# A change to a kernel

A Trainium2 kernel in raw Bass. Each change is traced through the code before it is run; then its result is given, and at the end why.

## The inputs

From the reference program:

~~~python
kernel_name = 'mk_vit_tower_d2_tok_img768_r4_172b73'
~~~

The reference program's inputs, by name, type and shape:

~~~text
x: float32 [128, 3, 64, 64]
L0_tok_ln_gamma: float32 [3840]
L0_tok_ln_beta: float32 [3840]
L0_tok_W: float32 [192, 3840]
L0_tok_b: float32 [192]
L0_attn_w_qkv: float32 [576, 192]
L0_attn_b_qkv: float32 [576]
L0_attn_w_proj: float32 [192, 192]
L0_attn_b_proj: float32 [192]
L0_ffn_gate_w: float32 [192, 4]
L0_ffn_gate_b: float32 [4]
L0_ffn_gate_center: float32 [4]
L0_ffn_w1: float32 [4, 192, 768]
L0_ffn_b1: float32 [4, 768]
L0_ffn_w2: float32 [4, 768, 192]
L0_ffn_b2: float32 [4, 192]
L1_attn_w_key: float32 [512, 192]
L1_attn_w_value: float32 [512, 192]
L1_attn_w_query: float32 [512, 192]
L1_attn_w_gate: float32 [8, 192]
L1_attn_w_out: float32 [192, 512]
L1_ffn_w_fc: float32 [192, 6144]
L1_ffn_w_proj: float32 [6144, 192]
L1_ffn_w_gate: float32 [192, 8]
~~~

## The kernel

This version passes the check below. Parts that the changes do not touch are left out, as marked.

~~~python
from contextlib import ExitStack
import concourse.bass as bass
from concourse import mybir
F32 = mybir.dt.float32
BF16 = mybir.dt.bfloat16
I32 = mybir.dt.int32
I16 = mybir.dt.int16
U32 = mybir.dt.uint32
ALU = mybir.AluOpType
ACT = mybir.ActivationFunctionType
AX = mybir.AxisListType
IMGS, CH, SIDE = 128, 3, 64
PATCH = 16
GRID = SIDE // PATCH
NTOK = GRID * GRID
TOKS = IMGS * NTOK
DIM = 192
BLK = 8
NB = SIDE // BLK
BFEAT = CH * BLK * BLK
NCHUNK = 2 * 4 * CH
HEADS, HD = 12, 16
K1 = DIM - 128
ROUND = 12582912.0
LN_EPS = 1e-5
FQ_EPS = 1.1920929e-07
BANK_HEADS = [[0, 1, 8, 9], [2, 3, 10, 11], [4, 5], [6, 7]]
HEAD_AT = [0, 4, 8, 10]
SLOT_OF = {h: HEAD_AT[r] + s for r in range(4) for s, h in enumerate(BANK_HEADS[r])}
E0, E1 = 4, 8
HID = 768
HCH = HID // 128
TILES0 = (TOKS + E0 * 127) // 128
TILES1 = (2 * TOKS + E1 * 127) // 128
NH1, DK1 = 8, 64
C_ID, C_TRI, C_ONE = 0, 128, 256
C_PA, C_PB, C_KE, C_KO = 384, 385, 386, 387
C_DEC, C_SEL = 388, 404
C_IOTA = 420
C_TILE = 428
C_P = 468
C_IOTA128 = 471
C_SEG = C_IOTA128 + 128
C_END = C_SEG + E0 * 16 + E1 * 32
def center(k):
    P, b, c = k // 12, k % 12 // 3 - 1, k % 3
    if b not in (0, 1):
        return None
    return (slice(64, 128) if P == 0 else slice(0, 64)), b * 3 + c
def build(nc, x_strips, x_blocks, tok_w, tok_w_un, tok_gb, tok_b, consts, qkv_w, qkv_b, proj_w, proj_b,
          gate0_w, gate0_b, ffn0_a, ffn0_b, ffn0_2, ffn0_b2, lin_q, lin_kT, lin_vT, lin_oT, lin_gT,
          gate1_w, ffn1_a, ffn1_b, ffn1_2, rows0, rows1, made0, made1, out):
    with ExitStack() as ctx:
        def sb(name, shape, dt=F32):
            return ctx.enter_context(nc.sbuf_tensor(name, shape, dt))
        sems = {}
        def sem(name):
            if name not in sems:
                sems[name] = ctx.enter_context(nc.semaphore(name))
            return sems[name]
        cst = sb("cst", [128, C_END])
        h = sb("h", [128, NTOK, DIM])
        xn = sb("xn", [128, NTOK, DIM])
        xT0 = sb("xT0", [128, TOKS])
        xT1 = sb("xT1", [128, TOKS])
        arena = sb("arena", [128, 33024])
        stat = sb("stat", [128, 512])
        def view(off, shape, dt=F32, parts=slice(0, 128)):
            words = 1
            for n in shape:
                words *= n
            if dt in (BF16, I16):
                words //= 2
            v = arena[parts, off:off + words]
            if dt != F32:
                v = v.bitcast(dt)
            if len(shape) == 2:
                v = v.rearrange("p (a b) -> p a b", a=shape[0])
            if len(shape) == 3:
                v = v.rearrange("p (a b c) -> p a b c", a=shape[0], b=shape[1])
            if len(shape) == 4:
                v = v.rearrange("p (a b c d) -> p a b c d", a=shape[0], b=shape[1], c=shape[2])
            return v
        ident = cst[:, C_ID:C_ID + 128]
        ones = cst[:, C_ONE:C_ONE + 128]
        mask_a, mask_b = cst[:, C_PA:C_PA + 1], cst[:, C_PB:C_PB + 1]
        mask_ke, mask_ko = cst[:, C_KE:C_KE + 1], cst[:, C_KO:C_KO + 1]
        at = 0
# ... lines 89 to 110 left out
        low = sb("low", [128, DIM])
        identb_sb = sb("identb", [128, 128], BF16)
        pbc = sb("pbc", [128, 2, DIM])
        F1 = dict(n=1, E=E1, sel=2, tiles=TILES1, rows=K1, w1a=view(0, [E1 * HID]), w1b=view(E1 * HID, [E1 * HID]),
                  w2=view(2 * E1 * HID, [E1 * HCH * DIM]), seg=C_SEG + E0 * 16, src=rows1, made=made1, func=ACT.Gelu_apprx_tanh)
        f0_at = 2 * E1 * HID + E1 * HCH * DIM
        F0 = dict(n=0, E=E0, sel=1, tiles=TILES0, rows=K1 + 1, w1a=view(f0_at, [E0 * HID]), w1b=view(f0_at + E0 * HID, [E0 * HID]),
                  w2=view(f0_at + 2 * E0 * HID, [E0 * HCH * DIM]), seg=C_SEG, src=rows0, made=made0, func=ACT.Gelu)
        b2_row = view(f0_at + 2 * E0 * HID + E0 * HCH * DIM, [E0 * DIM], parts=slice(0, 1))
        gate_w0 = [sb("gate0_w0", [128, E0]), sb("gate1_w0", [128, E1])]
        gate_w1 = [sb("gate0_w1", [K1 + 1, E0]), sb("gate1_w1", [K1, E1])]
        gate_c = sb("gate_c", [K1 + 1, E0])
        rt = sb("rt", [128, 1664])
        from_i = sb("from_i", [128, 40], I32)
        to_i = sb("to_i", [128, 40], I32)
        iota_bf = sb("iota_bf", [128, 128], BF16)
        te_i = sb("te_i", [1, 2, 40], I32)
        pk = sb("pk", [128, 2, NTOK])
        xnf = xn[:].rearrange("p a b -> p (a b)")
        hg = xnf[:, 0:2 * HID].rearrange("p (a b) -> p a b", a=2)
        hT = xnf[:, 2 * HID:4 * HID].rearrange("p (a b) -> p a b", a=2)
        sT0, sT1 = xT0[:, 0:256], xT1[:, 0:256]
        sx = xT0[:, 256:256 + 4 * DIM].rearrange("p (a b) -> p a b", a=4)
        yo = xT0[:, 1024:1024 + 4 * DIM].rearrange("p (a b) -> p a b", a=4)
        got = [xn[:], view(0, [NTOK, DIM])]
        place = xT0[:].bitcast(BF16).rearrange("p (c r) -> p c r", r=128)
        at = f0_at
        wqn = view(at, [4, DIM]); at += 4 * DIM
        wkT0 = view(at, [512]); at += 512
        wkT1 = view(at, [512]); at += 512
# ... lines 141 to 151 left out
        Bo = view(at, [DIM]); at += DIM
        PT = view(at, [TOKS]); at += TOKS
        ltmp = view(at, [64]); at += 64
        def steps_of(eng, tiles, step):
            turns = (tiles - 8) // 4
            for k in range(4):
                step(k, k, 0)
            with eng.Fori(1, 1 + turns) as j:
                for u in range(4):
                    step(4 * j + u, u, j)
            for k in range(4 + 4 * turns, tiles):
                step(k, k % 4, k // 4)
        def in_tile(F):
            per = 16 * F["sel"]
            return xT1[:, 512:512 + per * F["tiles"]].bitcast(BF16).rearrange("p (c a k) -> p c a k", c=per, a=2)
        def at_least(eng, s, value):
            if not isinstance(value, int) or value > 0:
                eng.wait_ge(s, value)
        kk0 = view(0, [64, 64]); kk1 = view(4096, [64, 64])
        q0 = view(8192, [TOKS]); q1 = view(10240, [TOKS])
        S = view(12288, [16, HEADS * 16])
# ... lines 173 to 184 left out
        ps = ctx.enter_context(nc.psum_tensor("ps", [128, 8, 512], F32))
        half_ps = [ps[:, b:b + 3, :].rearrange("p a b -> p (a b)") for b in (0, 5)]
        block = ctx.enter_context(nc.Block())
        def tiles_of(i):
            todo = []
            for k in range(NCHUNK):
                P, b = k // 12, k % 12 // 3 - 1
                strip = i + P
                rows = slice(64, 128) if strip == 0 else slice(0, 64) if strip == GRID else slice(0, 128)
                for j in range(GRID):
                    if 0 <= 2 * j + b < NB:
                        todo.append((k, rows, strip % GRID, 2 * j + b, j))
            return todo
        def tok_ps(t):
            i, j = t // GRID, t % GRID
            return ps[:, 4 * (i % 2) + j, 0:DIM]
        @block.sync
        def _(sp):
# ... lines 203 to 220 left out
            sp.dma_start(proj_b_row[:], proj_b).then_inc(sem("bproj_in"), 16)
            sp.dma_start(gate_w0[0][:], gate0_w[0:128, :]).then_inc(sem("gate_in"), 16)
            sp.dma_start(gate_w1[0][:], gate0_w[128:DIM + 1, :]).then_inc(sem("gate_in"), 16)
            sp.dma_start(gate_c[K1:K1 + 1, :], gate0_b).then_inc(sem("gate_in"), 16)
            sp.dma_start(gate_w0[1][:], gate1_w[0:128, :]).then_inc(sem("gate_in"), 16)
            sp.dma_start(gate_w1[1][:], gate1_w[128:DIM, :]).then_inc(sem("gate_in"), 16)
            for m in range(16):
                if m >= 4:
                    sp.wait_ge(sem("blk_read"), m - 3)
                sp.dma_start(blkbuf[:, m % 4], x_blocks[:, 4 * m:4 * m + 4, :]).then_inc(sem(f"blk_in{m % 4}"), 16)
            def rows_out(F):
                for i in range(4):
                    sp.wait_ge(sem("xn_ready"), 4 * (1 + 2 * F["n"]) + i + 1)
                    sp.dma_start(F["src"].rearrange("(b t) c -> b t c", t=NTOK)[:, 4 * i:4 * i + 4, :],
                                 xn[:, 4 * i:4 * i + 4, :]).then_inc(sem(f"rows_out{F['n']}"), 16)
            def outputs_in(F):
                n = F["n"]
                for u in range(4):
                    sp.wait_ge(sem(f"y_st{n}{u}"), 16 * ((F["tiles"] + 3 - u) // 4))
                for s in range(F["sel"]):
                    made = F["made"][TOKS * s:TOKS * s + TOKS, :].rearrange("(b t) c -> b t c", t=NTOK)
                    for i in range(4):
                        sp.dma_start(got[s][:, 4 * i:4 * i + 4, :], made[:, 4 * i:4 * i + 4, :]).then_inc(sem(f"back{n}_{4 * s + i}"), 16)
            sp.wait_ge(sem("wTr_ready"), 4)
            sp.dma_start(F0["w1a"], ffn0_a).then_inc(sem("ffn_in0"), 16)
            sp.dma_start(F0["w1b"][0:K1 + 1], ffn0_b).then_inc(sem("ffn_in0"), 16)
            sp.dma_start(F0["w2"], ffn0_2).then_inc(sem("ffn_in0"), 16)
            sp.dma_start(b2_row, ffn0_b2).then_inc(sem("ffn_in0"), 16)
            rows_out(F0)
            for e in range(0, E1, 2):
                a, b = e * HID, (e + 2) * HID
                sp.dma_start(F1["w1a"][:, a:b], ffn1_a[:, a:b]).then_inc(sem("ffn_in1"), 16)
                sp.dma_start(F1["w1b"][0:K1, a:b], ffn1_b[:, a:b]).then_inc(sem("ffn_in1"), 16)
                a, b = e * HCH * DIM, (e + 2) * HCH * DIM
                sp.dma_start(F1["w2"][:, a:b], ffn1_2[:, a:b]).then_inc(sem("ffn_in1"), 16)
            sp.wait_ge(sem("b_ps0"), TILES0)
            for dst, src in ((wqn, lin_q), (wkT0, lin_kT[0:128]), (wkT1[0:K1], lin_kT[128:DIM]), (wvT0, lin_vT[0:128]),
                             (wvT1[0:K1], lin_vT[128:DIM]), (woT, lin_oT), (wgT0, lin_gT[0:128]), (wgT1[0:K1], lin_gT[128:DIM])):
                sp.dma_start(dst, src).then_inc(sem("lin_in"), 16)
            outputs_in(F0)
            rows_out(F1)
            outputs_in(F1)
            sp.wait_ge(sem("h_final"), 1)
            sp.dma_start(out, h[:]).then_inc(sem("out_done"), 16)
            sp.wait_ge(sem("out_done"), 16)
        @block.gpsimd
        def _(pool):
            steps = [0]
            def link(ins):
                steps[0] += 1
                ins.then_inc(sem("pool_step"), 1)
                pool.wait_ge(sem("pool_step"), steps[0])
            pool.memset(xT1[K1:K1 + 1, :], 1.0).then_inc(sem("ones_row"), 1)
            pool.wait_ge(sem("ones_row"), 1)
            pool.memset(wnat[64:128, 4, :], 0.0).then_inc(sem("wnat_set"), 1)
            pool.wait_ge(sem("wnat_set"), 1)
            link(pool.memset(grid, 0.0))
            pool.memset(grid[:, :, :, 0:6:3], float(BFEAT // 2)).then_inc(sem("grid_set"), 1)
# ... lines 279 to 293 left out
            for s in (sum_g, sum_b):
                link(pool.tensor_tensor(s[:, 0:3, :], s[:, 0:3, :], s[:, 3:6, :], ALU.add))
                link(pool.tensor_tensor(s[:, 0, :], s[:, 0, :], s[:, 1, :], ALU.add))
                pool.tensor_tensor(s[:, 0, :], s[:, 0, :], s[:, 2, :], ALU.add).then_inc(sem("w_sums"), 1)
            def exchange(F):
                n, N = F["n"], F["tiles"]
                def load(k):
                    pool.indirect_dma_start(sx[:, k % 4], None, F["src"],
                                            bass.IndirectOffsetOnAxis(from_i[:, k:k + 1], 0)).then_inc(sem(f"sx_in{n}{k % 4}"), 16)
                pool.wait_ge(sem(f"rows_out{n}"), 64)
                pool.wait_ge(sem(f"places{n}"), 1)
                for k in range(4):
                    load(k)
                pool.wait_ge(sem(f"x_ps{n}"), 1)
                load(4)
                for k in range(N):
                    pool.wait_ge(sem(f"y_out{n}"), k + 1)
                    pool.indirect_dma_start(F["made"], bass.IndirectOffsetOnAxis(to_i[:, k:k + 1], 0), yo[:, k % 4],
                                            None).then_inc(sem(f"y_st{n}{k % 4}"), 16)
                    if k + 5 < N:
                        pool.wait_ge(sem(f"x_ps{n}"), k + 2)
                        load(k + 5)
            exchange(F0)
            pool.wait_ge(sem("xn_ready"), 12)
            pool.tensor_tensor(h[:], h[:], xn[:], ALU.add).then_inc(sem("h_plus_xn"), 1)
            exchange(F1)
        @block.scalar
        def _(act):
# ... lines 322 to 328 left out
            def transposed(stage):
                for i in range(4):
                    act.wait_ge(sem("xT_ps"), 4 * stage + i + 1)
                    act.activation(xT0[:].rearrange("p (b t) -> p b t", t=NTOK)[:, :, 4 * i:4 * i + 4],
                                   ps[:, 2 * (i % 2), :].rearrange("p (j b) -> p b j", j=4),
                                   ACT.Copy).then_inc(sem("xT0_ready"), 1)
# ... lines 335 to 364 left out
            def powers(part):
                act.wait_ge(sem("q_ready"), part + 1)
                act.activation(half_ps[part].bitcast(I32), qf[:, 1536 * part:1536 * part + 1536], ACT.Copy,
                               scale=-8388608.0, bias=157.0 * 8388608.0).then_inc(sem("power_ready"), 1)
            def guess(part):
                act.wait_ge(sem("exp_int"), part + 1)
                act.activation(half_ps[part], Em[:, 1536 * part:1536 * part + 1536], ACT.Ln, scale=2.0 ** -30).then_inc(sem("ln_out"), 1)
                act.wait_ge(sem("ln_out"), part + 1)
                act.activation(half_ps[part], half_ps[part], ACT.Exp, scale=-1.0).then_inc(sem("guess"), 1)
# ... lines 374 to 387 left out
            act.activation(aq[:, 8:16].rearrange("p a b -> p (a b)"), o1[:, 8:16].rearrange("p a b -> p (a b)"), ACT.Relu,
                           bias=stat[:, 9:10]).then_inc(sem("aq_act"), 1)
            act.wait_ge(sem("scalars"), 3)
            half = pp[:, 8:16].rearrange("p a b -> p (a b)")
            act.activation(half, half, ACT.Identity, bias=stat[:, 10:11], scale=stat[:, 7:8]).then_inc(sem("pp_rounded"), 1)
            act.wait_ge(sem("pp_rounded"), 1)
            act.activation(half, half, ACT.Relu, bias=stat[:, 9:10]).then_inc(sem("pp_act"), 1)
            def gelus(F):
                n, N = F["n"], F["tiles"]
                def step(k, u, fourth_k):
                    u = u % 2
                    at_least(act, sem(f"t_ps{n}"), 2 * k - 2)
                    for half in range(2):
                        act.wait_ge(sem(f"a_ps{n}"), 2 * k + half + 1)
                        act.activation(hg[:, u, 384 * half:384 * half + 384], ps[:, 1 + 2 * u + half, 0:384],
                                       F["func"]).then_inc(sem(f"g_out{n}"), 1)
                act.wait_ge(sem(f"rows_out{n}"), 64)
                steps_of(act, N, step)
            transposed(1)
            gelus(F0)
# ... lines 408 to 414 left out
            act.wait_ge(sem("soft_in"), 1)
            act.activation(rt[:, 128:256], rt[:, 128:256], ACT.Exp).then_inc(sem("soft_exp"), 1)
            gelus(F1)
        @block.tensor
        def _(pe):
            def transposes(stage, i, banks):
                pe.wait_ge(sem("xn_ready"), 4 * stage + i + 1)
                if i >= 2:
                    pe.wait_ge(sem("xT0_ready"), 4 * stage + i - 1)
                    pe.wait_ge(sem("xT1_ready"), 4 * stage + i - 1)
                for j in range(4):
                    pe.transpose(ps[:, 2 * (i % 2), 128 * j:128 * j + 128], xn[:, 4 * i + j, 0:128], ident)
                for j in range(4):
                    mm = pe.transpose(ps[0:K1, 2 * (i % 2) + 1, 128 * j:128 * j + 128], xn[:, 4 * i + j, 128:DIM], ident)
                mm.then_inc(sem("xT_ps"), 1)
            def spread(n):
                pe.wait_ge(sem("mm_ready"), n + 1)
                pe.transpose(ps[0:2, 7, 384:512], stat[:, 0:2], ident).then_inc(sem("mmT_ps"), 1)
                pe.wait_ge(sem("mm_diag"), n + 1)
                pe.matmul(ps[:, 6, 384:386], ones[0:2, :], stat[0:2, 4:6], start=True, stop=True).then_inc(sem("mm_ps"), 1)
# ... lines 435 to 477 left out
            def bank_free(m):
                pe.wait_ge(sem("qk_act"), sum(x % 3 != 1 for x in range(m + 1)))
                if m:
                    pe.wait_ge(sem("k_dve"), sum(x % 3 != 0 for x in range(m + 1)))
# ... lines 482 to 517 left out
            for tq in range(4):
                pe.wait_ge(sem("wTr_ready"), tq + 1)
                for tt in range(4):
                    T = 4 * tq + tt
# ... lines 522 to 559 left out
            def router(F):
                n, E = F["n"], F["E"]
                pe.wait_ge(sem("gate_in"), 80)
                if n == 0:
                    pe.wait_ge(sem("gate_bias"), 1)
                x0 = xT0[:].rearrange("p (b t) -> p b t", t=NTOK)
                x1 = xT1[0:F["rows"]].rearrange("p (b t) -> p b t", t=NTOK)
                def logits(i):
                    pe.wait_ge(sem("xT0_ready"), 4 * (1 + 2 * n) + i + 1)
                    pe.wait_ge(sem("xT1_ready"), 4 * (1 + 2 * n) + i + 1)
                    for t in range(4 * i, 4 * i + 4):
                        pe.matmul(ps[:, 4, E * t:E * t + E], x0[:, :, t], gate_w0[n][:], start=True, stop=False)
                        mm = pe.matmul(ps[:, 4, E * t:E * t + E], x1[:, :, t], gate_w1[n][:], start=False, stop=True)
                    return mm
                for i in range(4):
                    transposes(1 + 2 * n, i, 0)
                    if i:
                        logits(i - 1)
                mm = logits(3)
                mm.then_inc(sem("rt_ps"), 1)
                pe.wait_ge(sem("chosen"), n + 1)
                cols = E * 16 * F["sel"]
                oh = rt[:, 512:512 + cols]
                pe.matmul(ps[:, 5, 0:cols], cst[:, C_TRI:C_TRI + 128], oh, start=True, stop=True)
                pe.matmul(ps[:, 6, 0:cols], ones, oh, start=True, stop=True).then_inc(sem("rank_ps"), 1)
                pe.wait_ge(sem(f"hot{n}"), 1)
                for c in range(16 * F["sel"]):
                    mm = pe.matmul(ps[:, 7, 0:2 * F["tiles"]], place[:, c, :], in_tile(F)[:, c].rearrange("p a k -> p (a k)"),
                                   start=(c == 0), stop=(c == 16 * F["sel"] - 1))
                mm.then_inc(sem("inverse_ps"), 1)
            def experts(F):
                n, N, rows = F["n"], F["tiles"], F["rows"]
                def turn(k, u, fourth_k):
                    pe.wait_ge(sem(f"sx_in{n}{u}"), 16 * fourth_k + 16)
                    at_least(pe, sem(f"x_out{n}"), k)
                    pe.transpose(ps[:, 0, 0:128], sx[:, u, 0:128], ident)
                    pe.transpose(ps[0:K1, 0, 128:256], sx[:, u, 128:DIM], ident).then_inc(sem(f"x_ps{n}"), 1)
                def up(k, u, half, e):
                    if half == 0:
                        pe.wait_ge(sem(f"x_out{n}"), k + 1)
                    at_least(pe, sem(f"g_out{n}"), 2 * k - 3 + half)
                    o = ps[:, 1 + 2 * u + half, 0:384]
                    pe.matmul(o, sT0[:, 128 * u:128 * u + 128], F["w1a"][:, bass.ds(e + 384 * half, 384)], start=True, stop=False)
                    pe.matmul(o, sT1[0:rows, 128 * u:128 * u + 128], F["w1b"][0:rows, bass.ds(e + 384 * half, 384)],
                              start=False, stop=True).then_inc(sem(f"a_ps{n}"), 1)
                def offset(k, which):
                    return pe.value_load(te_i[0:1, which, bass.ds(k, 1)], min_val=0,
                                         max_val=(F["E"] - 1) * (HID, HCH * DIM)[which])
                def step(k, u4, fourth_k):
                    fixed = isinstance(k, int)
                    u = u4 % 2
                    if not fixed or k + 1 < N:
                        e = offset(k + 1, 0)
                    e2 = offset(k, 1)
                    if not fixed or k + 2 < N:
                        turn(k + 2, (u4 + 2) % 4, fourth_k + u4 // 2)
                    if not fixed or k + 1 < N:
                        up(k + 1, 1 - u, 0, e)
                    pe.wait_ge(sem(f"g_out{n}"), 2 * k + 2)
                    for half in range(2):
                        at_least(pe, sem(f"t_out{n}"), 2 * k - 1 + half)
                        for c in range(3):
                            mm = pe.transpose(ps[:, 5 + half, 128 * c:128 * c + 128],
                                              hg[:, u, 384 * half + 128 * c:384 * half + 128 * c + 128], ident)
                        mm.then_inc(sem(f"t_ps{n}"), 1)
                    if not fixed or k + 1 < N:
                        up(k + 1, 1 - u, 1, e)
                    pe.wait_ge(sem(f"t_out{n}"), 2 * k + 2)
                    at_least(pe, sem(f"y_out{n}"), k)
                    if n == 0:
                        pe.matmul(ps[:, 7, 0:DIM], ones[0:1, :], b2_row[:, bass.ds(pe.snap(e2 // HCH), DIM)], start=True, stop=False)
                    for c in range(HCH):
                        mm = pe.matmul(ps[:, 7, 0:DIM], hT[:, u, 128 * c:128 * c + 128], F["w2"][:, bass.ds(e2 + DIM * c, DIM)],
                                       start=(n == 1 and c == 0), stop=(c == HCH - 1))
                    mm.then_inc(sem(f"b_ps{n}"), 1)
                pe.wait_ge(sem(f"tiles_ready{n}"), 1)
                pe.wait_ge(sem(f"ffn_in{n}"), 64 if n == 0 else 16 * 3 * E1 // 2)
                turn(0, 0, 0)
                turn(1, 1, 0)
                e = offset(0, 0)
                up(0, 0, 0, e)
                up(0, 0, 1, e)
                steps_of(pe, N, step)
            router(F0)
            experts(F0)
# ... lines 645 to 678 left out
        def _(dve):
            steps = [0]
            def link(ins):
                steps[0] += 1
                ins.then_inc(sem("dve_step"), 1)
                dve.wait_ge(sem("dve_step"), steps[0])
            def rsqrt(y, v, a, b):
                link(dve.tensor_scalar(a.bitcast(U32), v.bitcast(U32), 1, None, ALU.logical_shift_right))
                link(dve.tensor_scalar(y.bitcast(I32), a.bitcast(I32), -1.0, float(0x5F3759DF), ALU.mult, ALU.add))
                for _ in range(4):
                    link(dve.scalar_tensor_tensor(a, y, -0.5, y, ALU.mult, ALU.mult))
                    link(dve.tensor_tensor(b, a, v, ALU.mult))
                    link(dve.scalar_tensor_tensor(y, b, 1.5, y, ALU.add, ALU.mult))
# ... lines 692 to 708 left out
            def ln_stats(start, end):
                for t in range(start, end):
                    ins = dve.bn_stats(st[:, t], h[:, t, :])
                return ins
# ... lines 713 to 725 left out
            def transposed(stage):
                for i in range(4):
                    dve.wait_ge(sem("xT_ps"), 4 * stage + i + 1)
                    dve.tensor_copy(xT1[0:K1].rearrange("p (b t) -> p b t", t=NTOK)[:, :, 4 * i:4 * i + 4],
                                    ps[0:K1, 2 * (i % 2) + 1, :].rearrange("p (j b) -> p b j", j=4)
                                    ).then_inc(sem("xT1_ready"), 1)
# ... lines 732 to 791 left out
                def scale_error():
                    link(dve.tensor_scalar(whi.bitcast(U32), wsc.bitcast(U32), 0xFFFFF000, None, ALU.bitwise_and))
                    dve.tensor_tensor(wlo, wsc, whi, ALU.subtract)
                    link(dve.scalar_tensor_tensor(wer, whi, 127.5, wabs, ALU.mult, ALU.subtract))
                    link(dve.scalar_tensor_tensor(wer, wlo, 127.5, wer, ALU.mult, ALU.add))
# ... lines 797 to 884 left out
            def flat(ap):
                return ap.rearrange("p a b -> p (a b)")
            def rows(ap):
                return ap.rearrange("p (a b) -> p a b", b=16)
            rmax, rsum = stat[:, 288:480], view(24576, [192])
            part_of = [(slice(1536 * x, 1536 * x + 1536), slice(96 * x, 96 * x + 96)) for x in range(2)]
            def across(ap, part):
                return ap[:, part_of[part][1]].unsqueeze(2).to_broadcast([128, 96, 16])
            def quotients(part):
                c, b = part_of[part]
                link(dve.tensor_reduce(rmax[:, b], rows(lev[:, c]), AX.X, ALU.max))
                link(dve.tensor_scalar(rmax[:, b], rmax[:, b], 15.0, None, ALU.min))
                link(dve.scalar_tensor_tensor(rows(nd[:, c]), rows(lev[:, c]), 15.0, across(rmax, part), ALU.min, ALU.subtract))
                dve.tensor_scalar(qf[:, c], nd[:, c], inv_x0, 0.46875, ALU.mult, ALU.subtract).then_inc(sem("q_ready"), 1)
                dve.wait_ge(sem("q_ready"), part + 1)
            def exponentials(part):
                c, b = part_of[part]
                link(dve.scalar_tensor_tensor(rr[:, c], qf[:, c], neg_x0, nd[:, c], ALU.mult, ALU.add))
                link(dve.scalar_tensor_tensor(rb[:, c], rr[:, c], bb, rr[:, c], ALU.add, ALU.mult))
                dve.wait_ge(sem("power_ready"), part + 1)
                link(dve.scalar_tensor_tensor(Ee[:, c], rb[:, c], cc, half_ps[part], ALU.add, ALU.mult))
                link(dve.tensor_scalar(Ee[:, c], Ee[:, c], 0.0, None, ALU.max))
                dve.tensor_scalar(Em[:, c], Ee[:, c], 1.0, None, ALU.max).then_inc(sem("exp_int"), 1)
                link(dve.tensor_reduce(rsum[:, b], rows(Ee[:, c]), AX.X, ALU.add))
            def weights(part):
                c, b = part_of[part]
                R = rho[:, c]
                dve.wait_ge(sem("exp_int"), part + 1)
                dve.wait_ge(sem("guess"), part + 1)
                link(dve.scalar_tensor_tensor(rb[:, c], Em[:, c], 2.0 ** -30, half_ps[part], ALU.mult, ALU.mult))
                link(dve.scalar_tensor_tensor(R, rb[:, c], 2.0, half_ps[part], ALU.subtract, ALU.mult))
                link(dve.scalar_tensor_tensor(rows(R), rows(R), -2.0 ** -30, across(rsum, part), ALU.mult, ALU.mult))
                link(dve.tensor_scalar(R, R, 8388608.0, 8388608.0, ALU.add, ALU.subtract))
                link(dve.tensor_scalar(R, R, 4 / 3, None, ALU.mult))
                link(dve.tensor_scalar(R.bitcast(U32), R.bitcast(U32), 0x7F800000, 0x7F800000, ALU.bitwise_and, ALU.bitwise_xor))
                dve.scalar_tensor_tensor(Em[:, c], Ee[:, c], 0.0, R, ALU.is_gt, ALU.mult).then_inc(sem("weights"), 1)
            def turned_weights(part):
                for tq in range(2 * part, 2 * part + 2):
                    quarter = slice(48 * tq, 48 * tq + 48)
                    dve.transpose(flat(wTr[:, quarter, :]),
                                  wx[:, quarter].rearrange("p a b c -> p (a b c)")).then_inc(sem("wTr_ready"), 1)
# ... lines 926 to 994 left out
            def choose(oh, p, idx, most, ge, E):
                iota = cst[:, C_IOTA:C_IOTA + E].unsqueeze(1).to_broadcast([128, NTOK, E])
                link(dve.tensor_reduce(most, p, AX.X, ALU.max))
                link(dve.tensor_tensor(ge, p, most.unsqueeze(2).to_broadcast([128, NTOK, E]), ALU.is_ge))
                link(dve.scalar_tensor_tensor(ge, ge, -8.0, iota, ALU.mult, ALU.add))
                link(dve.tensor_reduce(idx, ge, AX.X, ALU.min))
                link(dve.scalar_tensor_tensor(ge, iota, 8.0, idx.unsqueeze(2).to_broadcast([128, NTOK, E]), ALU.subtract, ALU.is_equal))
                link(dve.tensor_copy(oh.rearrange("p e t -> p t e"), ge))
            def route(F):
# ... lines 1004 to 1034 left out
                link(dve.tensor_tensor_scan(inc, cst[:, F["seg"]:F["seg"] + cols], tot, 0.0, ALU.mult, ALU.add))
# ... lines 1036 to 1060 left out
                link(dve.tensor_tensor(tk, cst[0:1, C_TILE:C_TILE + N].unsqueeze(1).to_broadcast([1, E - 1, N]),
                                       first[0:1, 1:E].unsqueeze(2).to_broadcast([1, E - 1, N]), ALU.is_ge))
                link(dve.tensor_reduce(rt[0:1, 1600:1600 + N], tk.rearrange("p e k -> p k e"), AX.X, ALU.add))
                dve.tensor_scalar(te_i[0:1, 0, 0:N], rt[0:1, 1600:1600 + N], float(HID), None, ALU.mult)
                dve.tensor_scalar(te_i[0:1, 1, 0:N], rt[0:1, 1600:1600 + N], float(HCH * DIM), None,
                                  ALU.mult).then_inc(sem(f"tiles_ready{n}"), 1)
                dump = rt[:, 1280:1280 + N]
                link(dve.tensor_scalar(dump, cst[:, C_TILE:C_TILE + N], 128.0, cst[:, C_P + 1 + n:C_P + 2 + n], ALU.mult, ALU.add))
# ... lines 1069 to 1080 left out
            def copies(F):
                n, N = F["n"], F["tiles"]
                def turned(k, u):
                    dve.wait_ge(sem(f"x_ps{n}"), k + 1)
                    at_least(dve, sem(f"a_ps{n}"), 2 * k - 2)
                    dve.tensor_copy(sT0[:, 128 * u:128 * u + 128], ps[:, 0, 0:128])
                    dve.tensor_copy(sT1[0:K1, 128 * u:128 * u + 128], ps[0:K1, 0, 128:256]).then_inc(sem(f"x_out{n}"), 1)
                def step(k, u4, fourth_k):
                    u = u4 % 2
                    if not isinstance(k, int) or k + 2 < N:
                        turned(k + 2, u)
                    at_least(dve, sem(f"b_ps{n}"), k - 1)
                    for half in range(2):
                        dve.wait_ge(sem(f"t_ps{n}"), 2 * k + half + 1)
                        dve.tensor_copy(hT[:, u, 384 * half:384 * half + 384], ps[:, 5 + half, 0:384]).then_inc(sem(f"t_out{n}"), 1)
                    dve.wait_ge(sem(f"b_ps{n}"), k + 1)
                    at_least(dve, sem(f"y_st{n}{u4}"), 16 * fourth_k)
                    dve.tensor_copy(yo[:, u4], ps[:, 7, 0:DIM]).then_inc(sem(f"y_out{n}"), 1)
                turned(0, 0)
                turned(1, 1)
                steps_of(dve, N, step)
# ... lines 1102 to 1173 left out
    seg = np.ones((E0 * 16 + E1 * 32,))
# ... lines 1175 to 1178 left out
def lay_out(inputs):
# ... lines 1180 to 1185 left out
    def tok(w):
        n = w.shape[0]
        w = w.reshape(n, 2, BLK, 2, BLK, 5, CH)
        sh = np.empty((128, 2, 4, CH, n), w.dtype)
        un = np.empty((128, 2, CH, n), w.dtype)
        for P in range(2):
            for b in range(-1, 3):
                g = {(0, 0): 1, (1, 1): 2, (0, 1): 3, (1, 0): 4}[P, int(b >= 1)]
                sh[:, P, b + 1] = w[:, :, :, (b + 1) % 2, :, g, :].transpose(1, 2, 3, 4, 0).reshape(128, CH, n)
        for b in range(2):
            un[:, b] = w[:, ::-1, :, b, :, 0, :].transpose(1, 2, 3, 4, 0).reshape(128, CH, n)
        return sh.reshape(128, NCHUNK, n), un.reshape(128, 6, n)
# ... lines 1198 to 1205 left out
    def chunked(w):
        return w.reshape(-1, 128, w.shape[-1]).transpose(1, 0, 2)
    d["gate0_w"] = np.concatenate([a["L0_ffn_gate_w"], a["L0_ffn_gate_b"][None]])
    d["gate0_b"] = a["L0_ffn_gate_center"][None]
    up = a["L0_ffn_w1"].transpose(1, 0, 2).reshape(DIM, E0 * HID)
    d["ffn0_a"], d["ffn0_b"] = up[:128], np.concatenate([up[128:], a["L0_ffn_b1"].reshape(1, -1)])
    d["ffn0_2"] = a["L0_ffn_w2"].reshape(E0, HCH, 128, DIM).transpose(2, 0, 1, 3).reshape(128, -1)
    d["ffn0_b2"] = a["L0_ffn_b2"].reshape(1, -1)
    d["lin_q"] = chunked(a["L1_attn_w_query"])
    d["lin_kT"], d["lin_vT"] = a["L1_attn_w_key"].T, a["L1_attn_w_value"].T
    d["lin_oT"] = chunked(a["L1_attn_w_out"].T)
    d["lin_gT"] = a["L1_attn_w_gate"].T
    d["gate1_w"] = a["L1_ffn_w_gate"]
    up = a["L1_ffn_w_fc"].reshape(DIM, HID, E1).transpose(0, 2, 1).reshape(DIM, E1 * HID)
    d["ffn1_a"], d["ffn1_b"] = up[:128], up[128:]
    d["ffn1_2"] = a["L1_ffn_w_proj"].reshape(HCH, 128, DIM, E1).transpose(1, 3, 0, 2).reshape(128, -1)
    return {k: np.ascontiguousarray(v) for k, v in d.items()}
def kernel(**inputs):
    import concourse.bacc as _bacc
    from concourse.bass_utils import run_bass_kernel_spmd as _run
    nc = _bacc.Bacc("TRN2", target_bir_lowering=False, num_devices=1)
    arrays = lay_out(inputs)
    args = {n: nc.dram_tensor(n, a.shape, F32, kind="ExternalInput").ap() for n, a in arrays.items()}
    args["out"] = nc.dram_tensor("out", (IMGS, NTOK, DIM), F32, kind="ExternalOutput").ap()
    for n, tiles in enumerate((TILES0, TILES1)):
        args[f"rows{n}"] = nc.dram_tensor(f"rows{n}", (TOKS, DIM), F32).ap()
        args[f"made{n}"] = nc.dram_tensor(f"made{n}", ((n + 1) * TOKS + 128 * tiles, DIM), F32).ap()
    build(nc, **args)
    r = _run(nc, [arrays], core_ids=[0])
    return r.results[0]["out"]
~~~

## The check

Each version is built for the chip and then run in the instruction-level simulator with its race detector on. The run must end, and the outputs must be finite and agree with the reference within bounds. A version can fail by a data race, a semaphore race, a deadlock, NaN or inf, wrong values, a read of memory that it has not written, or a refusal by the build. The simulator fills memory that was never written with NaN and refuses most reads of bytes that still belong to an earlier tile. The race detector takes semaphore waits and drains, with what follows from them, as order. Queue order serves between TensorE's matmuls and transposes, except in the row-tile case below; on another engine it does not order a compute instruction's write after an earlier compute instruction's read, whatever the distance. It also counts as data races, when nothing orders them, two engines on one PSUM bank and 32-partition quadrant, reads included; two matmuls from different row tiles of one tiling mode into one bank and quadrant; and two Pool instructions in which different Q7 cores both read or both write the same 16 partitions, the cores being counted from each operand's start partition. A wait on an engine's compute instruction covers its earlier compute instructions. Most reads of SBUF or PSUM bytes last written under another tensor's name are refused, padding included.

## Change 1, to the kernel above

~~~diff
--- before.py
+++ after.py
@@ -30,6 +30,8 @@
 E0, E1 = 4, 8
 HID = 768
 HCH = HID // 128
+UPW = HID + HID // 2 + HCH
+XW = 256
 TILES0 = (TOKS + E0 * 127) // 128
 TILES1 = (2 * TOKS + E1 * 127) // 128
 NH1, DK1 = 8, 64
@@ -48,8 +50,8 @@
         return None
     return (slice(64, 128) if P == 0 else slice(0, 64)), b * 3 + c
 def build(nc, x_strips, x_blocks, tok_w, tok_w_un, tok_gb, tok_b, consts, qkv_w, qkv_b, proj_w, proj_b,
-          gate0_w, gate0_b, ffn0_a, ffn0_b, ffn0_2, ffn0_b2, lin_q, lin_kT, lin_vT, lin_oT, lin_gT,
-          gate1_w, ffn1_a, ffn1_b, ffn1_2, rows0, rows1, made0, made1, out):
+          gate0_w, gate0_b, ffn0_up, ffn0_2, ffn0_b2, lin_q, lin_kT, lin_vT, lin_oT, lin_gT,
+          gate1_w, ffn1_up, ffn1_2, rows0, rows1, made0, made1, out):
     with ExitStack() as ctx:
         def sb(name, shape, dt=F32):
             return ctx.enter_context(nc.sbuf_tensor(name, shape, dt))
@@ -111,12 +113,15 @@
         low = sb("low", [128, DIM])
         identb_sb = sb("identb", [128, 128], BF16)
         pbc = sb("pbc", [128, 2, DIM])
-        F1 = dict(n=1, E=E1, sel=2, tiles=TILES1, rows=K1, w1a=view(0, [E1 * HID]), w1b=view(E1 * HID, [E1 * HID]),
-                  w2=view(2 * E1 * HID, [E1 * HCH * DIM]), seg=C_SEG + E0 * 16, src=rows1, made=made1, func=ACT.Gelu_apprx_tanh)
-        f0_at = 2 * E1 * HID + E1 * HCH * DIM
-        F0 = dict(n=0, E=E0, sel=1, tiles=TILES0, rows=K1 + 1, w1a=view(f0_at, [E0 * HID]), w1b=view(f0_at + E0 * HID, [E0 * HID]),
-                  w2=view(f0_at + 2 * E0 * HID, [E0 * HCH * DIM]), seg=C_SEG, src=rows0, made=made0, func=ACT.Gelu)
-        b2_row = view(f0_at + 2 * E0 * HID + E0 * HCH * DIM, [E0 * DIM], parts=slice(0, 1))
+        f0_at = 21504
+        F1 = dict(n=1, E=E1, sel=2, tiles=TILES1, rows=K1, up=ffn1_up, w2=view(0, [E1 * HCH * DIM]), seg=C_SEG + E0 * 16, src=rows1,
+                  made=made1)
+        F0 = dict(n=0, E=E0, sel=1, tiles=TILES0, rows=K1 + 1, up=ffn0_up, w2=view(f0_at, [E0 * HCH * DIM]), seg=C_SEG, src=rows0,
+                  made=made0)
+        b2_all = view(f0_at + E0 * HCH * DIM, [E0 * DIM])
+        up_at = f0_at + E0 * HCH * DIM + E0 * DIM
+        w_up = view(up_at, [4, UPW])
+        assert up_at + 4 * UPW <= 33024
         gate_w0 = [sb("gate0_w0", [128, E0]), sb("gate1_w0", [128, E1])]
         gate_w1 = [sb("gate0_w1", [K1 + 1, E0]), sb("gate1_w1", [K1, E1])]
         gate_c = sb("gate_c", [K1 + 1, E0])
@@ -124,17 +129,16 @@
         from_i = sb("from_i", [128, 40], I32)
         to_i = sb("to_i", [128, 40], I32)
         iota_bf = sb("iota_bf", [128, 128], BF16)
-        te_i = sb("te_i", [1, 2, 40], I32)
+        te_i = sb("te_i", [1, 3, 40], I32)
         pk = sb("pk", [128, 2, NTOK])
         xnf = xn[:].rearrange("p a b -> p (a b)")
-        hg = xnf[:, 0:2 * HID].rearrange("p (a b) -> p a b", a=2)
         hT = xnf[:, 2 * HID:4 * HID].rearrange("p (a b) -> p a b", a=2)
-        sT0, sT1 = xT0[:, 0:256], xT1[:, 0:256]
-        sx = xT0[:, 256:256 + 4 * DIM].rearrange("p (a b) -> p a b", a=4)
-        yo = xT0[:, 1024:1024 + 4 * DIM].rearrange("p (a b) -> p a b", a=4)
+        sT = xT0[:, 0:2 * XW].rearrange("p (a b) -> p a b", a=2)
+        sx = xT0[:, 2 * XW:6 * XW].rearrange("p (a b) -> p a b", a=4)
+        yo = xT1[:, 0:4 * DIM].rearrange("p (a b) -> p a b", a=4)
         got = [xn[:], view(0, [NTOK, DIM])]
         place = xT0[:].bitcast(BF16).rearrange("p (c r) -> p c r", r=128)
-        at = f0_at
+        at = E1 * HCH * DIM
         wqn = view(at, [4, DIM]); at += 4 * DIM
         wkT0 = view(at, [512]); at += 512
         wkT1 = view(at, [512]); at += 512
@@ -152,6 +156,7 @@
         Bo = view(at, [DIM]); at += DIM
         PT = view(at, [TOKS]); at += TOKS
         ltmp = view(at, [64]); at += 64
+        assert at <= f0_at
         def steps_of(eng, tiles, step):
             turns = (tiles - 8) // 4
             for k in range(4):
@@ -231,8 +236,18 @@
             def rows_out(F):
                 for i in range(4):
                     sp.wait_ge(sem("xn_ready"), 4 * (1 + 2 * F["n"]) + i + 1)
-                    sp.dma_start(F["src"].rearrange("(b t) c -> b t c", t=NTOK)[:, 4 * i:4 * i + 4, :],
-                                 xn[:, 4 * i:4 * i + 4, :]).then_inc(sem(f"rows_out{F['n']}"), 16)
+                    dst = F["src"].rearrange("(b t) c -> b t c", t=NTOK)[:, 4 * i:4 * i + 4, :]
+                    sp.dma_start(dst[:, :, 0:DIM], xn[:, 4 * i:4 * i + 4, :]).then_inc(sem(f"rows_out{F['n']}"), 16)
+                    sp.dma_start(dst[:, :, DIM:XW], xn[:, 4 * i:4 * i + 4, 128:DIM]).then_inc(sem(f"rows_out{F['n']}"), 16)
+            def up_weights(F):
+                n = F["n"]
+                sp.wait_ge(sem(f"tiles_ready{n}"), 1)
+                for k in range(F["tiles"]):
+                    if k >= 4:
+                        sp.wait_ge(sem(f"g_out{n}" if n == 0 else f"a_ps{n}"), 2 * (k - 3))
+                    e = sp.value_load(te_i[0:1, 0, k:k + 1], min_val=0, max_val=128 * (F["E"] - 1))
+                    width = UPW if n == 0 else UPW - HCH
+                    sp.dma_start(w_up[:, k % 4, 0:width], F["up"][bass.ds(e, 128), :]).then_inc(sem(f"up_in{n}{k % 4}"), 16)
             def outputs_in(F):
                 n = F["n"]
                 for u in range(4):
@@ -242,23 +257,19 @@
                     for i in range(4):
                         sp.dma_start(got[s][:, 4 * i:4 * i + 4, :], made[:, 4 * i:4 * i + 4, :]).then_inc(sem(f"back{n}_{4 * s + i}"), 16)
             sp.wait_ge(sem("wTr_ready"), 4)
-            sp.dma_start(F0["w1a"], ffn0_a).then_inc(sem("ffn_in0"), 16)
-            sp.dma_start(F0["w1b"][0:K1 + 1], ffn0_b).then_inc(sem("ffn_in0"), 16)
             sp.dma_start(F0["w2"], ffn0_2).then_inc(sem("ffn_in0"), 16)
-            sp.dma_start(b2_row, ffn0_b2).then_inc(sem("ffn_in0"), 16)
+            sp.dma_start(b2_all, ffn0_b2.to_broadcast([128, E0 * DIM])).then_inc(sem("b2_in"), 16)
             rows_out(F0)
+            up_weights(F0)
             for e in range(0, E1, 2):
-                a, b = e * HID, (e + 2) * HID
-                sp.dma_start(F1["w1a"][:, a:b], ffn1_a[:, a:b]).then_inc(sem("ffn_in1"), 16)
-                sp.dma_start(F1["w1b"][0:K1, a:b], ffn1_b[:, a:b]).then_inc(sem("ffn_in1"), 16)
                 a, b = e * HCH * DIM, (e + 2) * HCH * DIM
                 sp.dma_start(F1["w2"][:, a:b], ffn1_2[:, a:b]).then_inc(sem("ffn_in1"), 16)
-            sp.wait_ge(sem("b_ps0"), TILES0)
             for dst, src in ((wqn, lin_q), (wkT0, lin_kT[0:128]), (wkT1[0:K1], lin_kT[128:DIM]), (wvT0, lin_vT[0:128]),
                              (wvT1[0:K1], lin_vT[128:DIM]), (woT, lin_oT), (wgT0, lin_gT[0:128]), (wgT1[0:K1], lin_gT[128:DIM])):
                 sp.dma_start(dst, src).then_inc(sem("lin_in"), 16)
             outputs_in(F0)
             rows_out(F1)
+            up_weights(F1)
             outputs_in(F1)
             sp.wait_ge(sem("h_final"), 1)
             sp.dma_start(out, h[:]).then_inc(sem("out_done"), 16)
@@ -300,7 +311,7 @@
                 def load(k):
                     pool.indirect_dma_start(sx[:, k % 4], None, F["src"],
                                             bass.IndirectOffsetOnAxis(from_i[:, k:k + 1], 0)).then_inc(sem(f"sx_in{n}{k % 4}"), 16)
-                pool.wait_ge(sem(f"rows_out{n}"), 64)
+                pool.wait_ge(sem(f"rows_out{n}"), 128)
                 pool.wait_ge(sem(f"places{n}"), 1)
                 for k in range(4):
                     load(k)
@@ -394,14 +405,21 @@
             act.activation(half, half, ACT.Relu, bias=stat[:, 9:10]).then_inc(sem("pp_act"), 1)
             def gelus(F):
                 n, N = F["n"], F["tiles"]
-                def step(k, u, fourth_k):
-                    u = u % 2
-                    at_least(act, sem(f"t_ps{n}"), 2 * k - 2)
+                def step(k, u4, fourth_k):
+                    u = u4 % 2
+                    at_least(act, sem(f"b_ps{n}"), k - 1)
                     for half in range(2):
                         act.wait_ge(sem(f"a_ps{n}"), 2 * k + half + 1)
-                        act.activation(hg[:, u, 384 * half:384 * half + 384], ps[:, 1 + 2 * u + half, 0:384],
-                                       F["func"]).then_inc(sem(f"g_out{n}"), 1)
-                act.wait_ge(sem(f"rows_out{n}"), 64)
+                        if n == 0:
+                            for c in range(3):
+                                b1 = w_up[:, u4, UPW - HCH + 3 * half + c:UPW - HCH + 3 * half + c + 1]
+                                ins = act.activation(hT[:, u, 384 * half + 128 * c:384 * half + 128 * c + 128],
+                                                     ps[:, 1 + 2 * u + half, 128 * c:128 * c + 128], ACT.Gelu, bias=b1)
+                        else:
+                            ins = act.activation(hT[:, u, 384 * half:384 * half + 384], ps[:, 1 + 2 * u + half, 0:384],
+                                                 ACT.Gelu_apprx_tanh)
+                        ins.then_inc(sem(f"g_out{n}"), 1)
+                act.wait_ge(sem(f"rows_out{n}"), 128)
                 steps_of(act, N, step)
             transposed(1)
             gelus(F0)
@@ -593,52 +611,43 @@
                     pe.wait_ge(sem(f"sx_in{n}{u}"), 16 * fourth_k + 16)
                     at_least(pe, sem(f"x_out{n}"), k)
                     pe.transpose(ps[:, 0, 0:128], sx[:, u, 0:128], ident)
-                    pe.transpose(ps[0:K1, 0, 128:256], sx[:, u, 128:DIM], ident).then_inc(sem(f"x_ps{n}"), 1)
-                def up(k, u, half, e):
-                    if half == 0:
-                        pe.wait_ge(sem(f"x_out{n}"), k + 1)
-                    at_least(pe, sem(f"g_out{n}"), 2 * k - 3 + half)
-                    o = ps[:, 1 + 2 * u + half, 0:384]
-                    pe.matmul(o, sT0[:, 128 * u:128 * u + 128], F["w1a"][:, bass.ds(e + 384 * half, 384)], start=True, stop=False)
-                    pe.matmul(o, sT1[0:rows, 128 * u:128 * u + 128], F["w1b"][0:rows, bass.ds(e + 384 * half, 384)],
-                              start=False, stop=True).then_inc(sem(f"a_ps{n}"), 1)
-                def offset(k, which):
-                    return pe.value_load(te_i[0:1, which, bass.ds(k, 1)], min_val=0,
-                                         max_val=(F["E"] - 1) * (HID, HCH * DIM)[which])
+                    pe.transpose(ps[:, 0, 128:256], sx[:, u, 128:256], ident).then_inc(sem(f"x_ps{n}"), 1)
+                def up(k, u4, fourth_k):
+                    u = u4 % 2
+                    pe.wait_ge(sem(f"up_in{n}{u4}"), 16 * fourth_k + 16)
+                    pe.wait_ge(sem(f"x_out{n}"), k + 1)
+                    at_least(pe, sem(f"g_out{n}"), 2 * k - 2)
+                    w = w_up[:, u4]
+                    def o(c):
+                        return ps[:, 1 + 2 * u + c // 3, 128 * (c % 3):128 * (c % 3) + 128]
+                    for c in range(HCH):
+                        pe.matmul(o(c), w[:, 128 * c:128 * c + 128], sT[:, u, 0:128], start=(c % 3 == 0), stop=False,
+                                  skip_group_check=True)
+                    for c in range(3):
+                        cols = slice(HID + 128 * c, HID + 128 * c + 128)
+                        m0 = pe.matmul(o(c), w[0:64, cols], sT[0:64, u, 128:256], start=False, stop=True, skip_group_check=True)
+                        m1 = pe.matmul(o(3 + c), w[64:128, cols], sT[64:128, u, 128:256], start=False, stop=True, skip_group_check=True)
+                    m0.then_inc(sem(f"a_ps{n}"), 1)
+                    m1.then_inc(sem(f"a_ps{n}"), 1)
                 def step(k, u4, fourth_k):
                     fixed = isinstance(k, int)
                     u = u4 % 2
-                    if not fixed or k + 1 < N:
-                        e = offset(k + 1, 0)
-                    e2 = offset(k, 1)
+                    e2 = pe.value_load(te_i[0:1, 1, bass.ds(k, 1)], min_val=0, max_val=(F["E"] - 1) * HCH * DIM)
                     if not fixed or k + 2 < N:
                         turn(k + 2, (u4 + 2) % 4, fourth_k + u4 // 2)
                     if not fixed or k + 1 < N:
-                        up(k + 1, 1 - u, 0, e)
+                        up(k + 1, (u4 + 1) % 4, fourth_k + (u4 + 1) // 4)
                     pe.wait_ge(sem(f"g_out{n}"), 2 * k + 2)
-                    for half in range(2):
-                        at_least(pe, sem(f"t_out{n}"), 2 * k - 1 + half)
-                        for c in range(3):
-                            mm = pe.transpose(ps[:, 5 + half, 128 * c:128 * c + 128],
-                                              hg[:, u, 384 * half + 128 * c:384 * half + 128 * c + 128], ident)
-                        mm.then_inc(sem(f"t_ps{n}"), 1)
-                    if not fixed or k + 1 < N:
-                        up(k + 1, 1 - u, 1, e)
-                    pe.wait_ge(sem(f"t_out{n}"), 2 * k + 2)
-                    at_least(pe, sem(f"y_out{n}"), k)
-                    if n == 0:
-                        pe.matmul(ps[:, 7, 0:DIM], ones[0:1, :], b2_row[:, bass.ds(pe.snap(e2 // HCH), DIM)], start=True, stop=False)
+                    at_least(pe, sem(f"y_out{n}"), k - 1)
                     for c in range(HCH):
-                        mm = pe.matmul(ps[:, 7, 0:DIM], hT[:, u, 128 * c:128 * c + 128], F["w2"][:, bass.ds(e2 + DIM * c, DIM)],
-                                       start=(n == 1 and c == 0), stop=(c == HCH - 1))
+                        mm = pe.matmul(ps[:, 6 + u, 0:DIM], hT[:, u, 128 * c:128 * c + 128], F["w2"][:, bass.ds(e2 + DIM * c, DIM)],
+                                       start=(c == 0), stop=(c == HCH - 1))
                     mm.then_inc(sem(f"b_ps{n}"), 1)
                 pe.wait_ge(sem(f"tiles_ready{n}"), 1)
-                pe.wait_ge(sem(f"ffn_in{n}"), 64 if n == 0 else 16 * 3 * E1 // 2)
                 turn(0, 0, 0)
                 turn(1, 1, 0)
-                e = offset(0, 0)
-                up(0, 0, 0, e)
-                up(0, 0, 1, e)
+                up(0, 0, 0)
+                pe.wait_ge(sem(f"ffn_in{n}"), 16 if n == 0 else 16 * E1 // 2)
                 steps_of(pe, N, step)
             router(F0)
             experts(F0)
@@ -1061,7 +1070,8 @@
                 link(dve.tensor_tensor(tk, cst[0:1, C_TILE:C_TILE + N].unsqueeze(1).to_broadcast([1, E - 1, N]),
                                        first[0:1, 1:E].unsqueeze(2).to_broadcast([1, E - 1, N]), ALU.is_ge))
                 link(dve.tensor_reduce(rt[0:1, 1600:1600 + N], tk.rearrange("p e k -> p k e"), AX.X, ALU.add))
-                dve.tensor_scalar(te_i[0:1, 0, 0:N], rt[0:1, 1600:1600 + N], float(HID), None, ALU.mult)
+                dve.tensor_scalar(te_i[0:1, 0, 0:N], rt[0:1, 1600:1600 + N], 128.0, None, ALU.mult)
+                dve.tensor_scalar(te_i[0:1, 2, 0:N], rt[0:1, 1600:1600 + N], float(DIM), None, ALU.mult)
                 dve.tensor_scalar(te_i[0:1, 1, 0:N], rt[0:1, 1600:1600 + N], float(HCH * DIM), None,
                                   ALU.mult).then_inc(sem(f"tiles_ready{n}"), 1)
                 dump = rt[:, 1280:1280 + N]
@@ -1083,19 +1093,22 @@
                 def turned(k, u):
                     dve.wait_ge(sem(f"x_ps{n}"), k + 1)
                     at_least(dve, sem(f"a_ps{n}"), 2 * k - 2)
-                    dve.tensor_copy(sT0[:, 128 * u:128 * u + 128], ps[:, 0, 0:128])
-                    dve.tensor_copy(sT1[0:K1, 128 * u:128 * u + 128], ps[0:K1, 0, 128:256]).then_inc(sem(f"x_out{n}"), 1)
+                    dve.tensor_copy(sT[:, u, :], ps[:, 0, 0:256]).then_inc(sem(f"x_out{n}"), 1)
                 def step(k, u4, fourth_k):
                     u = u4 % 2
                     if not isinstance(k, int) or k + 2 < N:
                         turned(k + 2, u)
-                    at_least(dve, sem(f"b_ps{n}"), k - 1)
-                    for half in range(2):
-                        dve.wait_ge(sem(f"t_ps{n}"), 2 * k + half + 1)
-                        dve.tensor_copy(hT[:, u, 384 * half:384 * half + 384], ps[:, 5 + half, 0:384]).then_inc(sem(f"t_out{n}"), 1)
+                    if n == 0:
+                        e = dve.value_load(te_i[0:1, 2, bass.ds(k, 1)], min_val=0, max_val=(E0 - 1) * DIM)
                     dve.wait_ge(sem(f"b_ps{n}"), k + 1)
                     at_least(dve, sem(f"y_st{n}{u4}"), 16 * fourth_k)
-                    dve.tensor_copy(yo[:, u4], ps[:, 7, 0:DIM]).then_inc(sem(f"y_out{n}"), 1)
+                    if n == 0:
+                        ins = dve.tensor_tensor(yo[:, u4], ps[:, 6 + u, 0:DIM], b2_all[:, bass.ds(e, DIM)], ALU.add)
+                    else:
+                        ins = dve.tensor_copy(yo[:, u4], ps[:, 6 + u, 0:DIM])
+                    ins.then_inc(sem(f"y_out{n}"), 1)
+                if n == 0:
+                    dve.wait_ge(sem("b2_in"), 16)
                 turned(0, 0)
                 turned(1, 1)
                 steps_of(dve, N, step)
@@ -1207,8 +1220,14 @@
         return w.reshape(-1, 128, w.shape[-1]).transpose(1, 0, 2)
     d["gate0_w"] = np.concatenate([a["L0_ffn_gate_w"], a["L0_ffn_gate_b"][None]])
     d["gate0_b"] = a["L0_ffn_gate_center"][None]
-    up = a["L0_ffn_w1"].transpose(1, 0, 2).reshape(DIM, E0 * HID)
-    d["ffn0_a"], d["ffn0_b"] = up[:128], np.concatenate([up[128:], a["L0_ffn_b1"].reshape(1, -1)])
+    def up_blocks(w, bias):
+        low, high = w[:, 128:, 0:HID // 2], w[:, 128:, HID // 2:]
+        parts = [w[:, 0:128, :], np.concatenate([low, high], 1)]
+        if bias is not None:
+            parts.append(bias.reshape(-1, HCH, 128).transpose(0, 2, 1))
+        w = np.concatenate(parts, 2)
+        return w.reshape(-1, w.shape[2])
+    d["ffn0_up"] = up_blocks(a["L0_ffn_w1"], a["L0_ffn_b1"])
     d["ffn0_2"] = a["L0_ffn_w2"].reshape(E0, HCH, 128, DIM).transpose(2, 0, 1, 3).reshape(128, -1)
     d["ffn0_b2"] = a["L0_ffn_b2"].reshape(1, -1)
     d["lin_q"] = chunked(a["L1_attn_w_query"])
@@ -1216,8 +1235,7 @@
     d["lin_oT"] = chunked(a["L1_attn_w_out"].T)
     d["lin_gT"] = a["L1_attn_w_gate"].T
     d["gate1_w"] = a["L1_ffn_w_gate"]
-    up = a["L1_ffn_w_fc"].reshape(DIM, HID, E1).transpose(0, 2, 1).reshape(DIM, E1 * HID)
-    d["ffn1_a"], d["ffn1_b"] = up[:128], up[128:]
+    d["ffn1_up"] = up_blocks(a["L1_ffn_w_fc"].reshape(DIM, HID, E1).transpose(2, 0, 1), None)
     d["ffn1_2"] = a["L1_ffn_w_proj"].reshape(HCH, 128, DIM, E1).transpose(1, 3, 0, 2).reshape(128, -1)
     return {k: np.ascontiguousarray(v) for k, v in d.items()}
 def kernel(**inputs):
@@ -1228,7 +1246,7 @@
     args = {n: nc.dram_tensor(n, a.shape, F32, kind="ExternalInput").ap() for n, a in arrays.items()}
     args["out"] = nc.dram_tensor("out", (IMGS, NTOK, DIM), F32, kind="ExternalOutput").ap()
     for n, tiles in enumerate((TILES0, TILES1)):
-        args[f"rows{n}"] = nc.dram_tensor(f"rows{n}", (TOKS, DIM), F32).ap()
+        args[f"rows{n}"] = nc.dram_tensor(f"rows{n}", (TOKS, XW), F32).ap()
         args[f"made{n}"] = nc.dram_tensor(f"made{n}", ((n + 1) * TOKS + 128 * tiles, DIM), F32).ap()
     build(nc, **args)
     r = _run(nc, [arrays], core_ids=[0])
~~~

### Trace

**1. Hunks in order.**
- Constants: `UPW`=768+384+6=1158, `XW`=256.
- Arena: F1 `w2` at 0, F0 `w2` at 21504, `b2_all`, four-slot `w_up`; `w1a`, `w1b`, `b2_row` go.
- `te_i` gets a third row; `hg` goes; `sT`, `sx` in `xT0`; `yo` moves to `xT1`; lin views start at 9216.
- SP: doubled `rows_out`, new `up_weights`, `b2_in`; the `b_ps0` wait goes.
- Pool waits for 128.
- ACT writes `hT` directly.
- PE: full transpose of the second half, `up` with 64-row matmuls, y in banks 6+u; `t_ps`/`t_out` go.
- DVE: one `sT` copy, bias add, new register load.
- Host layout; `rows` width 256.

**2. Arena bounds.** F0 `w2` is 21504..26112, `b2_all` ..26880, `w_up` ..26880+4632=31512, under 33024. F1 `w2` is 0..9216. The lin views formerly fitted 21504..33024, 11520 words, and now have 9216..21504, 12288 words, so `assert at <= f0_at` holds. `te_i` grows by 160 bytes; no sum is needed.

**3. Arena reuse.** Is the removed `sp.wait_ge(sem("b_ps0"), TILES0)` missed? It protected lin loads over F0 weights; lin is now at 9216..21504 and F0 at 21504 up. Layer 0 attention data under the lin and F1 regions is finished before `tiles_ready0`, on which SP waits in `up_weights(F0)`. F0 `w2` and `b2_all` are still loaded after `wTr_ready` 4, as the old loads in the same span were; partitions 65..127 of 24576..26880 are new at that time. `rsum` at 24576 is read in `weights`, before `wTr_ready`. Other views there are in left-out lines. `got[1]` (0..3072) overwrites F1 `w2` only after all `y_st1`, which follow all y matmuls.

**4. Host layout against the matmuls.** `up_blocks` gives [E,128,768], then [low over high] [E,128,384], then bias [E,128,6]: width 1158, or 1152 for layer 1. Chunk c<3 takes rows 0:64 at HID+128c (features 128.., hidden 128c); chunk 3+c takes rows 64:128 of the same columns, hidden 384+128c. The moving rows 64:128 of `sT[:, u, 128:256]` come from columns 192:256 of `sx`, the copy written by `dst[:, :, DIM:XW]`. So both halves carry features 128..191. The output is hidden × token, which is the `lhsT` for `w2` chunk c. The values agree.

**5. PSUM bits.** `start=(c % 3 == 0)` clears a bank over all four quadrants; c=1,2 find clear bits and overwrite disjoint columns. The 64-row matmuls then add on set bits. No second start hits a bank between. This is the sequence the Trainium skill's PSUM page allows for groups sharing a bank.

**6. Row tiles.** Do `m0` (rows 0..63) and `m1` (rows 64..127) share a bank? With u=0, `m0` goes to bank 1 and `m1` to bank 2; with u=1, banks 3 and 4. They never meet. Router 1 has a K=64 matmul into bank 4 on rows 0..63, but `chosen` and later waits stand before `up(1)` on that bank. Can `m1`'s increment meet the ACT wait `2*k + half + 1` meant for `m0`? The Trainium skill's tensor engine page says matmuls start and end in program order even across tiles; `m0` precedes `m1`, so count 2k+1 is `m0`. A stricter view in the checker remains a residual risk.

**7. Slots of `w_up`.** F0 load 4 waits `g_out0`≥2: gelu 0 done, which includes the last bias read. Load 18 waits 30: gelus 0..14 done, slot 2 free. F1 load 38 waits `a_ps1`≥70: up(34) done. PE: `up(k + 1, (u4 + 1) % 4, fourth_k + (u4 + 1) // 4)`; at k=3 it waits slot 0 ≥32, load 4. For k=7 (j=1,u=3), slot 0 ≥48, load 8. At N=19 turns=2, the tail is 12..18; up(18) waits slot 2 ≥80, its fifth load. ACT reads bias after `a_ps`, itself behind `up_in`.

**8. The pipeline.** DVE `turned(k)` waits `a_ps`≥2k-2, up(k-2) done, so `sT[u]` is free. Up(k) waits `g_out`≥2k-2, so the banks are read. ACT waits `b_ps`≥k-1, y(k-2) done, so `hT[u]` is free. PE y(k) waits `y_out`≥k-1, DVE k-2 done, bank 6+u free. At k=5: turn(7) needs `x_out`≥7, produced by DVE step 4 after `b_ps`≥4 (y3) and `a_ps`≥10 (up4), all issued. Up(6) needs `g_out`≥10: ACT 4. Then `g_out`≥12 needs ACT 5 with `b_ps`≥4. No cycle. The last step 18 omits turn and up, and needs `g_out`≥38, ACT's total.

**9. Counts.** `rows_out`: 8 DMAs × 16=128, used by Pool and ACT. `ffn_in0` 16, `ffn_in1` 4×16=64=16·8//2. `b2_in` is issued before F0 rows. `load(k+5)` waits `x_ps`≥k+2, freeing slot (k+1)%4. Stores and `16*fourth_k` are unchanged.

**10. Does DVE read `te_i` row 2 too early?** The row is written by an unlinked `tensor_scalar`, and DVE never waits on `tiles_ready`. The following `link(dve.tensor_scalar(dump, ...))` waits for a later DVE instruction, which covers the earlier ones. The layer 1 rewrite comes after SP's loads through `up_in`, `a_ps` and `y_st`, and after DVE's own through later links.

**11. `yo` in `xT1`.** Columns 0..767 now include partition 64, the ones row, and `in_tile` from 512. The last printed need of the ones row is router 0; experts no longer use it, and F1 rows are K1=64. The layer 1 attention PE lines are left out; its printed weights use `[0:K1]`. `in_tile` is read before `b_ps`≥1, on which the first `yo` write waits. Stage 2 refills `xT1` after `outputs_in(F0)` has seen all `y_st0`.

**12. `sx`, `sT`, `hT`.** `place` fills up to all of `xT0`; Pool loads wait `places{n}`, after `inverse_ps`. Its production line is left out, but the positions come from that product. DVE writes `sT` after `x_ps`. ACT overwrites `xn` after rows 128 and `a_ps`, which lies behind DVE's `x_out` as the old `hg` write did.

**13. Operand legality.** The DVE add has one PSUM and one SBUF input. ACT bias is [128,1] fp32. 64-row operands both start at 64. `ds(e, DIM)` ends at 768, `ds(e, 128)` ends at E·128. Banks 6 and 7 were drained by DVE before `places`.

**14. Weighing.** No printed line yields a fault. The riskiest access is the pair of 64-row matmuls with their separate `a_ps` increments; `o(c)` against `o(3 + c)` keeps the banks apart and program order fixes the counts. Left-out readers of the `xT1` ones row are the second doubt. The forecast is a pass.

Verdict before the run: it passes the check (chance of passing: 82 in 100).

### Result

The version passed the check.

## Why change 1 passed

A near version failed with a data race:

~~~text
RaceCondition: Single-core race (core 0)
WRITE(arena) without proper synchronization with prior op READ(arena) which is Activation instruction #63, but this WRITE is only synchronized with Activation instructions through #62. The current op is SDMA packets on HWDGE queue of SP (qSPDynamicHW) engines 0,1,2,3,4,5,6,7,8,9,10,11,12,13,14,15 (#62 on engine 0).
Prior Instruction I-1660 : ACT Activation wait:S[a_ps0]>=1 out=[dt.float32@xn_set+1536:[[3072, 128], [1, 128]]] in=[dt.float32@ps_set+512:[[4096, 128], [1, 128]], dt.float32@arena_set+28032:[[33024, 128], [1, 1]], 1, 0] func=ActivationFunctionType.Gelu 
[cut]
~~~

From that version to this one:

~~~diff
--- before.py
+++ after.py
@@ -245,5 +245,5 @@
                 for k in range(F["tiles"]):
                     if k >= 4:
-                        sp.wait_ge(sem(f"a_ps{n}"), 2 * (k - 3))
+                        sp.wait_ge(sem(f"g_out{n}" if n == 0 else f"a_ps{n}"), 2 * (k - 3))
                     e = sp.value_load(te_i[0:1, 0, k:k + 1], min_val=0, max_val=128 * (F["E"] - 1))
                     width = UPW if n == 0 else UPW - HCH
~~~

The easiest place to break is the four-slot `w_up` ring in layer 0, because each slot has two readers. PE reads the weights in `up`; ACT later reads `b1` from the last six columns of the slot. SP may reload only after the later reader.

The passing line waits for `g_out0` at `2 * (k - 3)`. Load 4 waits for 2, so both halves of gelu 0 are done. Only the third activation of each half increments, but a wait on an ACT instruction covers its earlier ones. That rule comes from the check's text.

The near version waited for `a_ps0`≥2, which shows only that PE finished `up(0)`. Its message names an ACT read at arena offset 28032: `up_at` 26880 plus 1152, slot 0's first bias column. The output at xn offset 1536 is the start of `hT`, and the wait `a_ps0`≥1 marks step 0, half 0. The unordered SP write is therefore likely load 4. The message cuts off before its operands.

Layer 1 may keep `a_ps1`. It has no bias, loads `UPW - HCH` columns, and only PE reads the slot; the last load, 38, waits for 70, so `up` 0 to 34 are done.

On a chip. No chip run of this version is shown, and a pass in the simulator leaves that open.

The trace in hindsight. The forecast was right. Step 7 decided it: load 4 waits for gelu 0, "which includes the last bias read", and with it the earlier bias read in the near version's message. Step 14 ranked the 64-row matmuls as riskiest instead; the near version's run shows the slot reload was a real danger.

Step 13 is false in "64-row operands both start at 64": that holds for `m1`, while both operands of `m0` start at partition 0.

The pass settles, for the checker, step 6's doubt about the separate `a_ps` increments and step 14's about unseen readers of the ones row. Steps 3, 11, 12 and 13 rested partly on left-out lines: other arena views, layer 1 attention, the increment of `places`, and the draining of banks 6 and 7.

To carry over. When per-step data such as a bias is packed into a DMA-refilled weight slot, list every engine that reads the slot and make the refill wait on the last reader's completion. Check this separately for each layer whose set of readers differs.
